# A change to a kernel

A Trainium2 kernel in raw Bass. Each change is traced through the code before it is run; then its result is given, and at the end why.

## The inputs

From the reference program:

~~~python
kernel_name = 'mk_gnn_resnorm_d1_gnn_r8_220b8f'
_drawn_inputs = setup_inputs
def setup_inputs(seed: int=0):
    np.random.seed(seed)
    _w = jnp.asarray
    def _rec_inputs():
        import jax
        import jax.numpy as jnp
        _gk = jax.random.key(seed)
        x = -0.0005121 + 1.001 * jax.random.normal(jax.random.fold_in(_gk, 1), (6250, 64), jnp.float32)
        _s = jax.random.randint(jax.random.fold_in(_gk, 2), (100000,), 0, 6250, jnp.int32)
        _d = jax.random.randint(jax.random.fold_in(_gk, 3), (100000,), 0, 6250, jnp.int32)
        _loop = jnp.arange(6250, dtype=jnp.int32)
        src = jnp.concatenate([_s, _d, _loop])
        dst = jnp.concatenate([_d, _s, _loop])
        _o = jnp.argsort(dst, stable=True)
        src = src[_o]
        dst = dst[_o]
        edge_attr_64 = -8.16379e-05 + 0.999858 * jax.random.normal(jax.random.fold_in(_gk, 11), (206250, 64), jnp.float32)
        return (x, src, dst, edge_attr_64)
    x, src, dst, edge_attr_64 = _rec_inputs()
    def _L0_gnn_setup():
        import jax, jax.numpy as jnp
        import numpy as np
        N = 6250
        EG = 200000
        IN = 64
        OUT = 64
        H = 4
        D = OUT // H
        key = jax.random.key(seed)
        ks = jax.random.split(key, 12)
        s = 1.0 / np.sqrt(IN)
        return {'x': jax.random.normal(ks[0], (N, IN), jnp.float32), 'edge_attr': jax.random.normal(ks[1], (EG, IN), jnp.float32), 'edge_index': jax.random.randint(ks[2], (2, EG), 0, N, jnp.int32), 'Wq': jax.random.uniform(ks[3], (OUT, IN), jnp.float32, -s, s), 'bq': jax.random.uniform(ks[4], (OUT,), jnp.float32, -s, s), 'Wk': jax.random.uniform(ks[5], (OUT, IN), jnp.float32, -s, s), 'bk': jax.random.uniform(ks[6], (OUT,), jnp.float32, -s, s), 'We': jax.random.uniform(ks[7], (OUT, IN), jnp.float32, -s, s), 'be': jax.random.uniform(ks[8], (OUT,), jnp.float32, -s, s), 'Wv': jax.random.uniform(ks[9], (OUT, IN), jnp.float32, -s, s), 'bv': jax.random.uniform(ks[10], (OUT,), jnp.float32, -s, s)}
    _L0_gnn_all = _L0_gnn_setup()
    _L0_gnn_in = {k: v for k, v in _L0_gnn_all.items() if k in ('Wq', 'bq', 'Wk', 'bk', 'We', 'be', 'Wv', 'bv')}
    del _L0_gnn_all
    return {'x': x, 'src': src, 'dst': dst, 'edge_attr_64': edge_attr_64, 'L0_gnn_Wq': _L0_gnn_in['Wq'], 'L0_gnn_bq': _L0_gnn_in['bq'], 'L0_gnn_Wk': _L0_gnn_in['Wk'], 'L0_gnn_bk': _L0_gnn_in['bk'], 'L0_gnn_We': _L0_gnn_in['We'], 'L0_gnn_be': _L0_gnn_in['be'], 'L0_gnn_Wv': _L0_gnn_in['Wv'], 'L0_gnn_bv': _L0_gnn_in['bv']}
def setup_inputs(seed=0):
    import zlib
    import numpy as np
    out = dict(_drawn_inputs(seed))
    spreads = {}
    factors = {'L0_gnn_bq': 2.919}
    for name, (base, spread) in spreads.items():
        noise = np.random.default_rng([zlib.crc32(name.encode()), seed]).standard_normal(out[name].shape)
        drawn = base * np.exp(spread * noise) if base else spread * noise
        out[name] = jnp.asarray(drawn.astype(out[name].dtype))
    for name, factor in factors.items():
        out[name] = (out[name] * factor).astype(out[name].dtype)
    return out
~~~

## The kernel

This version passes the check below. Parts that the changes do not touch are left out, as marked.

~~~python
from contextlib import ExitStack
import concourse.bass as bass
from concourse import mybir
F32 = mybir.dt.float32
BF16 = mybir.dt.bfloat16
I32 = mybir.dt.int32
ALU = mybir.AluOpType
ACT = mybir.ActivationFunctionType
AX_X = mybir.AxisListType.X
ds = bass.ds
P = 128
N = 6250
E = 206250
F = 64
H = 4
D = F // H
CLIP = 5.0
EPS = 1e-5
W = 64
T = 8
PAIRS = T // 2
TILES = -(-E // P)
G = -(-TILES // T)
LAST_PAIRS = (TILES - (G - 1) * T + 1) // 2
SLOTS = 4
EARLY = 2
ITERS = (G - 1) // SLOTS
NT = -(-N // P)
NPAD = NT * P
PASSES = -(-NPAD // W)
# ... lines 31 to 36 stand in the diff
def gnn_kernel(nc, xT, x_by_node, w_kvq, We_t, be_row, src_tab, dst_tab, dst_first, attr, out):
    ctx = ExitStack()
    with ctx:
        def sb(name, shape, dt):
            return ctx.enter_context(nc.sbuf_tensor(name, shape, dt))
        def ps(name, shape, dt):
            return ctx.enter_context(nc.psum_tensor(name, shape, dt))
        def sem(name):
            return ctx.enter_context(nc.semaphore(name))
        kv_table = nc.dram_tensor("kv_table", [NPAD, 2 * F], F32, kind="Internal").ap()
        q_table = nc.dram_tensor("q_table", [NPAD, 3 * F], BF16, kind="Internal").ap()
        xT_sb = sb("xT_sb", [P, NPAD], F32)
        w_sb = sb("w_sb", [P, 3 * F], F32)
        kv_stage = sb("kv_stage", [P, NT, 2 * F], F32)
        q_stage = sb("q_stage", [P, NT, 3, F], BF16)
        q_rest = sb("q_rest", [P, 2, CH, F], F32)
        acc = sb("acc", [F, NPAD], F32)
        src_sb = sb("src_sb", [P, GPAD * T], I32)
        dst_i = sb("dst_i", [P, G, T], I32)
        dst_rel = sb("dst_rel", [P, G, T], F32)
        first_i = sb("first_i", [P, G], I32)
        base_f = sb("base_f", [P, G], F32)
        base_i = sb("base_i", [P, G], I32)
        limits = sb("limits", [P, 2], F32)
        limits_all = sb("limits_all", [P, 2], F32)
        flags = sb("flags", [P, 4], F32)
# ... lines 63 to 68 stand in the diff
        idx = sb("idx", [P, SLOTS, T], I32)
        kv = sb("kv", [P, SLOTS, T, 2 * F], F32)
        attr_sb = sb("attr_sb", [P, SLOTS, PAIRS * P], F32)
        q_win = sb("q_win", [P, SLOTS, 2, 3, F], BF16)
        onehot = sb("onehot", [P, 2, T, W], F32)
        onehot_t = sb("onehot_t", [P, PAIRS, P], BF16)
        kq = sb("kq", [P, T, F], F32)
        kqe = sb("kqe", [P, T, F], F32)
        score = sb("score", [P, T * H], F32)
        score_c = sb("score_c", [P, T * H], F32)
# ... lines 79 to 87 stand in the diff
        rstd = sb("rstd", [P, NT], F32)
        ee_ps = [ps(f"ee_ps{i}", [P, T, F], F32) for i in range(2)]
        qe_ps = [ps(f"qe_ps{i}", [P, T, F], F32) for i in range(2)]
        oht_ps = ps("oht_ps", [P, PAIRS, P], F32)
        sum_ps = ps("sum_ps", [P, 4, P], F32)
        iota_bank = ps("iota_bank", [P, 512], F32)
        exp_bank = ps("exp_bank", [P, T, F], F32)
        iota_ps = iota_bank[:, 0:W]
        p_ps = exp_bank[:].rearrange("p a b -> p (a b)")[:, 0:T * H]
        kv_banks = [ee_ps[0], ee_ps[1], qe_ps[0], qe_ps[1]]
# ... lines 98 to 118 stand in the diff
        q_part1 = sem("q_part1")
        q_staged = sem("q_staged")
        kv_stored = sem("kv_stored")
        q_stored = sem("q_stored")
# ... lines 123 to 133 stand in the diff
        rstd_made = sem("rstd_made")
        y_done = sem("y_done")
        y_stored = sem("y_stored")
        attr_loaded = [sem(f"attr_loaded{j}") for j in range(SLOTS)]
        q_loaded = [sem(f"q_loaded{j}") for j in range(SLOTS)]
        kv_gathered = [sem(f"kv_gathered{j}") for j in range(SLOTS)]
        slot_ready = sem("slot_ready")
        gathers_begun = sem("gathers_begun")
        onehot_made = sem("onehot_made")
        ee_made = sem("ee_made")
        onehot_turned = sem("onehot_turned")
        onehot_t_made = sem("onehot_t_made")
        qe_made = sem("qe_made")
        kq_made = sem("kq_made")
        kqe_made = sem("kqe_made")
        score_summed = sem("score_summed")
        score_clipped = sem("score_clipped")
        exp_made = sem("exp_made")
        msg_made = sem("msg_made")
        sums_made = sem("sums_made")
        acc_added = sem("acc_added")
        window_moved = sem("window_moved")
        pass_sems = range(attr_loaded[0].num, window_moved.num + 1)
        assert len(pass_sems) == 3 * SLOTS + 16
        def pairs_of(g):
            return LAST_PAIRS if isinstance(g, int) and g == G - 1 else PAIRS
        def gather(pool, g, slot):
            for t in range(2 * pairs_of(g)):
                pool.indirect_dma_start(
                    out=kv[:, slot, t, :], out_offset=None, in_=kv_table,
                    in_offset=bass.IndirectOffsetOnAxis(ap=idx[:, slot, t:t + 1], axis=0))\
                    .then_inc(kv_gathered[slot], 16)
        def copy_indices(dve, g, slot):
            return dve.tensor_copy(idx[:, slot, :], src_sb[:, ds(g * T, T)])
        with nc.Block() as block:
            @block.sync
            def _(sp):
                sp.dma_start(w_sb[:, :], w_kvq).then_inc(w_loaded, 16)
# ... lines 172 to 184 stand in the diff
                                 q_stage[:, c * CH:(c + 1) * CH, :, :]).then_inc(q_stored, 16)
                sp.wait_ge(we_loaded, 16 * 3)
                sp.wait_ge(acc_loaded, 16)
# ... lines 188 to 193 stand in the diff
                pool.memset(ones[:, :], 1.0).then_inc(consts_zeroed, 1)
                pool.memset(ident[:, :], 0.0).then_inc(ident_zeroed, 1)
                pool.wait_ge(ident_zeroed, 1)
                pool.affine_select(out=ident[:, :], in_=ident[:, :], compare_op=ALU.not_equal, fill=1.0,
                                   base=0, pattern=[[-1, P]], channel_multiplier=1).then_inc(ident_set, 1)
# ... lines 199 to 224 stand in the diff
                        pe.wait_ge(q_rested, c - 1)
                    for k in range(CH):
                        t = c * CH + k
                        mm = pe.matmul(bank(q_banks[c % 2], 512)[:, k * F:(k + 1) * F],
                                       xT_sb[:, t * P:(t + 1) * P], w_sb[:, 2 * F:3 * F], start=True, stop=True)
# ... lines 230 to 270 stand in the diff
                base_b = base_f[:, :].unsqueeze(2).to_broadcast([P, G, T])
                dve.tensor_tensor(dst_rel[:, :, :], dst_i[:, :, :], base_b, ALU.subtract).then_inc(dst_step, 1)
                dve.wait_ge(dst_step, 3)
# ... lines 274 to 288 stand in the diff
                dve.tensor_scalar(flags[:, 1:2], limits_all[:, 1:2], 0.0, None, ALU.is_gt).then_inc(dst_step, 1)
                dve.wait_ge(dst_step, 5)
                dve.tensor_tensor(flags[:, 2:3], flags[:, 0:1], flags[:, 1:2], ALU.max).then_inc(dst_step, 1)
                dve.wait_ge(dst_step, 6)
                dve.tensor_scalar(flags[:, 3:4], flags[:, 2:3], -1.0, 1.0, ALU.mult, ALU.add).then_inc(dst_step, 1)
                dve.tensor_scalar(passes_i[:, :], flags[:, 2:3], float(PASSES - 1), 1.0, ALU.mult, ALU.add)\
                   .then_inc(dst_step, 1)
                dve.wait_ge(dst_step, 8)
                dve.tensor_scalar(base_i[:, :], base_f[:, :], flags[:, 3:4], None, ALU.mult).then_inc(dst_step, 1)
                dve.scalar_tensor_tensor(out=dst_rel[:, :, :], in0=base_b, scalar=flags[:, 2:3],
                                         in1=dst_rel[:, :, :], op0=ALU.mult, op1=ALU.add).then_inc(dst_step, 1)
                dve.wait_ge(dst_step, 10)
        passes = nc.values_load(passes_i[0:1, 0:1], min_val=1, max_val=PASSES)
        with nc.Fori(0, passes) as this_pass:
            with nc.Block() as block:
                @block.sync
                def _(sp):
                    def load(g, slot):
                        n = pairs_of(g) * P
                        sp.dma_start(attr_sb[:, slot, 0:n], attr[ds(g, 1), :, 0:n].rearrange("o p n -> (o p) n"))\
                          .then_inc(attr_loaded[slot], 16)
                        base = sp.value_load(base_i[0:1, ds(g, 1)], min_val=0, max_val=BASE_MAX)
                        rows = q_table[ds(base, W), :].rearrange("n (s f) -> n s f", s=3)
                        sp.dma_start(q_win[0:W, slot, 0, :, :], rows).then_inc(q_loaded[slot], 16)
                        sp.dma_start(q_win[W:2 * W, slot, 1, :, :], rows).then_inc(q_loaded[slot], 16)
                    def load_next(g, slot):
                        sp.wait_ge(ee_made, g - SLOTS + 1)
                        sp.wait_ge(qe_made, g - SLOTS + 1)
                        load(g, slot)
                    for j in range(SLOTS):
                        load(j, j)
                    with sp.Fori(0, ITERS - 1) as i:
                        for j in range(SLOTS):
                            load_next(i * SLOTS + (SLOTS + j), j)
                    for g in range(ITERS * SLOTS, G):
                        load_next(g, g % SLOTS)
                @block.gpsimd
                def _(pool):
                    def gather_next(g, slot):
                        pool.wait_ge(slot_ready, g - SLOTS + 1)
                        pool.sem_inc(gathers_begun, 1)
                        gather(pool, g, slot)
                    with pool.If(this_pass > 0):
                        for g in range(EARLY):
                            gather(pool, g, g)
                    for g in range(EARLY, SLOTS):
                        gather(pool, g, g)
                    with pool.Fori(0, ITERS - 1) as i:
                        for j in range(SLOTS):
                            gather_next(i * SLOTS + (SLOTS + j), j)
                    for g in range(ITERS * SLOTS, G):
                        gather_next(g, g % SLOTS)
                @block.tensor
                def _(pe):
                    def edges_and_onehot(g, slot, turn):
                        n = pairs_of(g)
                        pe.wait_ge(attr_loaded[slot], 16 * (turn + 1))
                        ee = bank(ee_ps[slot % 2], n * P)
                        pe.matmul(ee, ones[:, :], be_sb[:, 0:2 * n, :].rearrange("p t f -> p (t f)"),
                                  start=True, stop=False)
                        for k in range(n):
                            mm = pe.matmul(ee[:, k * P:(k + 1) * P], attr_sb[:, slot, k * P:(k + 1) * P],
                                           we_sb[:, :], start=False, stop=(k == n - 1))
                        mm.then_inc(ee_made, 1)
                        pe.wait_ge(onehot_made, g + 1)
                        for k in range(n):
                            mm = pe.transpose(oht_ps[:, k, :],
                                              onehot[:, slot % 2, 2 * k:2 * k + 2, :].rearrange("p t w -> p (t w)"),
                                              ident[:, :])
                        mm.then_inc(onehot_turned, 1)
                    def fetch_q(g, slot, turn):
# ... lines 360 to 362 left out
                        for k in range(n):
                            for s in range(3):
                                mm = pe.matmul(bank(qe_ps[slot % 2], n * P)[:, k * P:(k + 1) * P],
                                               onehot_t[:, k, :], q_win[:, slot, :, s, :],
                                               start=(s == 0), stop=(s == 2))
                        mm.then_inc(qe_made, 1)
                    def sum_messages(g, slot):
                        n = 2 * pairs_of(g)
                        pe.wait_ge(msg_made, g + 1)
                        for t in range(n):
                            mm = pe.matmul(sum_ps[0:F, slot % 2, 0:W], msg[:, slot % 2, t, :],
                                           onehot[:, slot % 2, t, :], start=(t == 0), stop=(t == n - 1))
                        mm.then_inc(sums_made, 1)
                    def step(g, slot, ahead, ahead_slot, ahead_turn):
                        if ahead is not None:
                            edges_and_onehot(ahead, ahead_slot, ahead_turn)
                        sum_messages(g, slot)
                        if ahead is not None:
                            fetch_q(ahead, ahead_slot, ahead_turn)
                    edges_and_onehot(0, 0, 0)
                    fetch_q(0, 0, 0)
                    with pe.Fori(0, ITERS) as i:
                        for j in range(SLOTS):
                            step(i * SLOTS + j, j, i * SLOTS + (j + 1), (j + 1) % SLOTS, i + (j + 1) // SLOTS)
                    for g in range(ITERS * SLOTS, G):
                        a = g + 1 if g + 1 < G else None
                        step(g, g % SLOTS, a, (g + 1) % SLOTS, (g + 1) // SLOTS)
                @block.scalar
                def _(act):
                    def keep_onehot(g):
                        n = pairs_of(g)
                        act.wait_ge(onehot_turned, g + 1)
                        act.copy(onehot_t[:, 0:n, :], oht_ps[:, 0:n, :]).then_inc(onehot_t_made, 1)
                    def step(g, ahead):
                        n = 2 * pairs_of(g) * H
                        act.wait_ge(score_clipped, g + 1)
                        act.activation(p_ps[:, 0:n], score_c[:, 0:n], ACT.Exp).then_inc(exp_made, 1)
                        if ahead is not None:
                            keep_onehot(ahead)
                    keep_onehot(0)
                    with act.Fori(0, ITERS) as i:
                        for j in range(SLOTS):
                            step(i * SLOTS + j, i * SLOTS + (j + 1))
                    for g in range(ITERS * SLOTS, G):
                        step(g, g + 1 if g + 1 < G else None)
                @block.vector
                def _(dve):
                    def make_onehot(g, slot):
                        n = 2 * pairs_of(g)
                        dve.tensor_tensor(onehot[:, slot % 2, 0:n, :],
                                          iota_ps.unsqueeze(1).to_broadcast([P, n, W]),
                                          dst_rel[:, ds(g, 1), 0:n].rearrange("p o t -> p (o t)")
                                          .unsqueeze(2).to_broadcast([P, n, W]),
                                          ALU.is_equal).then_inc(onehot_made, 1)
                    def step(g, slot, turn, ahead, next_indices):
                        n = 2 * pairs_of(g)
                        dve.wait_ge(kv_gathered[slot], 16 * T * (turn + 1) if n == T else 16 * (T * turn + n))
                        dve.wait_ge(qe_made, g + 1)
                        dve.tensor_tensor(kq[:, 0:n, :], kv[:, slot, 0:n, 0:F], qe_ps[slot % 2][:, 0:n, :],
                                          ALU.mult).then_inc(kq_made, 1)
                        dve.wait_ge(kq_made, g + 1)
                        dve.wait_ge(ee_made, g + 1)
                        dve.tensor_tensor(kqe[:, 0:n, :], kq[:, 0:n, :], ee_ps[slot % 2][:, 0:n, :],
                                          ALU.mult).then_inc(kqe_made, 1)
                        dve.wait_ge(kqe_made, g + 1)
                        dve.tensor_reduce(score[:, 0:n * H],
                                          kqe[:, 0:n, :].rearrange("p t (h d) -> p (t h) d", d=D),
                                          AX_X, ALU.add).then_inc(score_summed, 1)
                        dve.wait_ge(score_summed, g + 1)
                        dve.tensor_scalar(score_c[:, 0:n * H], score[:, 0:n * H], -CLIP, CLIP,
                                          ALU.max, ALU.min).then_inc(score_clipped, 1)
                        if ahead is not None:
                            make_onehot(ahead, (slot + 1) % SLOTS)
                        dve.wait_ge(exp_made, g + 1)
                        dve.tensor_tensor(msg[:, slot % 2, 0:n, :].rearrange("p t (h d) -> p t h d", d=D),
                                          kv[:, slot, 0:n, F:2 * F].rearrange("p t (h d) -> p t h d", d=D),
                                          p_ps[:, 0:n * H].rearrange("p (t h) -> p t h", h=H)
                                          .unsqueeze(3).to_broadcast([P, n, H, D]),
                                          ALU.mult).then_inc(msg_made, 1)
                        if next_indices is not None:
                            dve.wait_ge(msg_made, g + 1)
                            copy_indices(dve, next_indices, slot).then_inc(slot_ready, 1)
                        base = dve.value_load(base_i[0:1, ds(g, 1)], min_val=0, max_val=BASE_MAX)
                        nodes = ds(base, W)
                        dve.wait_ge(sums_made, g + 1)
                        dve.tensor_tensor(acc[:, nodes], acc[:, nodes], sum_ps[0:F, slot % 2, 0:W],
                                          ALU.add).then_inc(acc_added, 1)
                        dve.wait_ge(acc_added, g + 1)
                    make_onehot(0, 0)
# ... lines 452 to 463 stand in the diff
            h_banks = [bank(b, CH * F).rearrange("p (t f) -> p t f", f=F) for b in (
                ee_ps[0], ee_ps[1], qe_ps[0], qe_ps[1], oht_ps, sum_ps, exp_bank)]
            assert len(h_banks) == CHUNKS
            @block.tensor
# ... lines 468 to 498 stand in the diff
                    dve.tensor_reduce(var[:, cols], sq_sb[:, c % 2, :, :], AX_X, ALU.add).then_inc(var_summed, 1)
# ... lines 500 to 517 stand in the diff
                    cols = slice(c * CH, (c + 1) * CH)
                    sp.wait_ge(y_done, c + 1)
                    sp.dma_start(out[:, cols, :], y_sb[:, cols, :]).then_inc(y_stored, 16)
                sp.wait_ge(y_stored, 16 * CHUNKS)
def kernel(x, src, dst, edge_attr_64, L0_gnn_Wq, L0_gnn_bq, L0_gnn_Wk, L0_gnn_bk, L0_gnn_We, L0_gnn_be,
           L0_gnn_Wv, L0_gnn_bv):
    import numpy as np
    import concourse.bacc as bacc
    from concourse.bass_utils import run_bass_kernel_spmd
    x, src, dst, edge_attr = (np.asarray(a) for a in (x, src, dst, edge_attr_64))
    Wq, bq, Wk, bk, We, be, Wv, bv = (np.asarray(a) for a in (
        L0_gnn_Wq, L0_gnn_bq, L0_gnn_Wk, L0_gnn_bk, L0_gnn_We, L0_gnn_be, L0_gnn_Wv, L0_gnn_bv))
    x_padded = np.zeros((NPAD, F), x.dtype)
    x_padded[:N] = x
    x_by_node = np.ascontiguousarray(x_padded.T)
    xT = np.ascontiguousarray(x_padded.reshape(P, NT, F).transpose(2, 1, 0)).reshape(F, NPAD)
    w_kvq = np.zeros((P, 3 * F), Wk.dtype)
    w_kvq[:F] = np.concatenate([Wk.T, Wv.T, Wq.T], 1)
    w_kvq[F] = np.concatenate([bk, bv, bq])
    def by_tile(a, fill, groups):
        padded = np.full(groups * T * P, fill, a.dtype)
        padded[:E] = a
        return np.ascontiguousarray(padded.reshape(groups * T, P).T)
    src_tab = by_tile(src, 0, GPAD)
    dst_tab = by_tile(dst, N, G).reshape(P, G, T)
    dst_first = np.ascontiguousarray(np.broadcast_to(dst[::T * P][None, :], (P, G)))
    attr = np.zeros((G * T * P, F), edge_attr.dtype)
    attr[:E] = edge_attr
    attr = np.ascontiguousarray(attr.reshape(G, PAIRS, 2, P, F).transpose(0, 2, 4, 1, 3)).reshape(G, 2 * F, PAIRS * P)
    arrays = {
        "xT": xT, "x_by_node": x_by_node, "w_kvq": w_kvq, "We_t": np.ascontiguousarray(We.T),
        "be_row": np.ascontiguousarray(be[None, :]), "src_tab": src_tab, "dst_tab": dst_tab,
        "dst_first": dst_first, "attr": attr,
# ... lines 551 to 554 left out
    out = nc.dram_tensor("out", (P, NT, F), F32, kind="ExternalOutput").ap()
    gnn_kernel(nc, *args, out)
    r = run_bass_kernel_spmd(nc, [arrays], core_ids=[0])
    return r.results[0]["out"].reshape(NPAD, F)[:N]
~~~

## The check

Each version is built for the chip and then run in the instruction-level simulator with its race detector on. The run must end, and the outputs must be finite and agree with the reference within bounds. A version can fail by a data race, a semaphore race, a deadlock, NaN or inf, wrong values, a read of memory that it has not written, or a refusal by the build. The simulator fills memory that was never written with NaN and refuses most reads of bytes that still belong to an earlier tile. The race detector takes semaphore waits and drains, with what follows from them, as order. Queue order serves between TensorE's matmuls and transposes, except in the row-tile case below; on another engine it does not order a compute instruction's write after an earlier compute instruction's read, whatever the distance. It also counts as data races, when nothing orders them, two engines on one PSUM bank and 32-partition quadrant, reads included; two matmuls from different row tiles of one tiling mode into one bank and quadrant; and two Pool instructions in which different Q7 cores both read or both write the same 16 partitions, the cores being counted from each operand's start partition. A wait on an engine's compute instruction covers its earlier compute instructions. Most reads of SBUF or PSUM bytes last written under another tensor's name are refused, padding included.

## Change 1, to the kernel above

~~~diff
--- before.py
+++ after.py
@@ -31,6 +31,7 @@
 BASE_MAX = NPAD - W
 CH = 7
 CHUNKS = NT // CH
+DVE_ONES = 4
 GPAD = (ITERS + 2) * SLOTS
 assert CHUNKS * CH == NT and PASSES * W == NPAD and N < NPAD
 assert ITERS * SLOTS < G <= GPAD and TILES % 2 == 0
@@ -63,6 +64,9 @@
         passes_i = sb("passes_i", [P, 1], I32)
         iota_i = sb("iota_i", [P, W], I32)
         ident = sb("ident", [P, P], F32)
+        center = sb("center", [F, F], F32)
+        zero = sb("zero", [P, 1], F32)
+        zero_exp = sb("zero_exp", [P, 1], F32)
         ones = sb("ones", [P, P], F32)
         be_sb = sb("be_sb", [P, T, F], F32)
         we_sb = sb("we_sb", [P, 2 * F], F32)
@@ -79,9 +83,6 @@
         msg = sb("msg", [P, 2, T, F], F32)
         sq_sb = sb("sq_sb", [P, 2, CH, F], F32)
         y_sb = sb("y_sb", [P, NT, F], F32)
-        c_sb = sb("c_sb", [P, NT, F], F32)
-        h_sum = sb("h_sum", [P, NT], F32)
-        neg_mean = sb("neg_mean", [P, NT], F32)
         var = sb("var", [P, NT], F32)
         var_e = sb("var_e", [P, NT], F32)
         std = sb("std", [P, NT], F32)
@@ -98,21 +99,27 @@
         q_banks = [oht_ps, sum_ps]
         def bank(b, n):
             return b[:].rearrange("p a b -> p (a b)")[:, 0:n]
+        def kv_part(c, half):
+            n = 4 if half == 0 else CH - 4
+            return bank(kv_banks[2 * (c % 2) + half], n * 2 * F).rearrange("p (t f) -> p t f", f=2 * F)
         w_loaded = sem("w_loaded")
         x_loaded = [sem(f"x_loaded{i}") for i in range(CHUNKS)]
         dst_loaded = sem("dst_loaded")
         src_loaded = sem("src_loaded")
         we_loaded = sem("we_loaded")
         acc_loaded = sem("acc_loaded")
-        ones_set = sem("ones_set")
+        ones_set = [sem("ones_set_dve"), sem("ones_set_pool")]
+        zero_set = sem("zero_set")
+        exp_warmed = sem("exp_warmed")
+        center_set = sem("center_set")
         idx_set = sem("idx_set")
         consts_zeroed = sem("consts_zeroed")
         ident_zeroed = sem("ident_zeroed")
         ident_set = sem("ident_set")
         iota_set = sem("iota_set")
         wq_scaled = sem("wq_scaled")
-        kv_computed = sem("kv_computed")
-        kv_staged = sem("kv_staged")
+        kv_computed = [sem("kv_computed_a"), sem("kv_computed_b")]
+        kv_staged = [sem("kv_staged_act"), sem("kv_staged_dve")]
         q_computed = sem("q_computed")
         q_part0 = sem("q_part0")
         q_rested = sem("q_rested")
@@ -123,11 +130,9 @@
         dst_step = sem("dst_step")
         limits_set = sem("limits_set")
         limits_joined = sem("limits_joined")
-        h_turned = sem("h_turned")
-        h_summed = sem("h_summed")
-        mean_made = sem("mean_made")
         h_centered = sem("h_centered")
         squared = sem("squared")
+        sqrt_warmed = sem("sqrt_warmed")
         var_summed = sem("var_summed")
         eps_added = sem("eps_added")
         std_rooted = sem("std_rooted")
@@ -172,13 +177,21 @@
                 for c in range(CHUNKS):
                     cols = slice(c * CH * P, (c + 1) * CH * P)
                     sp.dma_start(xT_sb[0:F, cols], xT[:, cols]).then_inc(x_loaded[c], 16)
+                sp.dma_start(src_sb[:, :], src_tab).then_inc(src_loaded, 16)
                 kv_rows = kv_table.rearrange("(p t) f -> p t f", t=NT)
                 q_rows = q_table.rearrange("(p t) (s f) -> p t s f", t=NT, s=3)
                 for c in range(CHUNKS):
-                    sp.wait_ge(kv_staged, 2 * (c + 1))
+                    sp.wait_ge(kv_staged[0], c + 1)
+                    sp.wait_ge(kv_staged[1], c + 1)
                     sp.dma_start(kv_rows[:, c * CH:(c + 1) * CH, :],
                                  kv_stage[:, c * CH:(c + 1) * CH, :]).then_inc(kv_stored, 16)
+                sp.dma_start(dst_i[:, :, :], dst_tab).then_inc(dst_loaded, 16)
+                sp.dma_start(first_i[:, :], dst_first).then_inc(dst_loaded, 16)
                 sp.dma_start(acc[:, :], x_by_node).then_inc(acc_loaded, 16)
+                sp.wait_ge(consts_zeroed, 4)
+                sp.dma_start(we_sb[0:F, 0:F], We_t).then_inc(we_loaded, 16)
+                sp.dma_start(we_sb[F:2 * F, F:2 * F], We_t).then_inc(we_loaded, 16)
+                sp.dma_start(be_sb[0:1, :, :], be_row.unsqueeze(1).to_broadcast([1, T, F])).then_inc(we_loaded, 16)
                 for c in range(CHUNKS):
                     sp.wait_ge(q_staged, c + 1)
                     sp.dma_start(q_rows[:, c * CH:(c + 1) * CH, :, :],
@@ -188,6 +201,8 @@
                 sp.wait_ge(q_stored, 16 * CHUNKS)
             @block.gpsimd
             def _(pool):
+                for c in range(DVE_ONES, CHUNKS):
+                    pool.memset(xT_sb[F:P, c * CH * P:(c + 1) * CH * P], 1.0).then_inc(ones_set[1], 1)
                 pool.memset(we_sb[:, :], 0.0).then_inc(consts_zeroed, 1)
                 pool.memset(be_sb[:, :, :], 0.0).then_inc(consts_zeroed, 1)
                 pool.memset(q_win[:, :, :, :, :], 0.0).then_inc(consts_zeroed, 1)
@@ -199,26 +214,32 @@
                 pool.iota(iota_i[:, :], pattern=[[1, W]], base=0, channel_multiplier=0).then_inc(iota_set, 1)
                 pool.wait_ge(idx_set, SLOTS)
                 pool.wait_ge(kv_stored, 16 * CHUNKS)
-                for g in range(EARLY):
+                for g in range(EARLY - 1):
                     gather(pool, g, g)
                 pool.wait_ge(limits_set, 2)
                 pool.partition_all_reduce(limits_all[:, :], limits[:, :], P,
                                           bass.bass_isa.ReduceOp.max).then_inc(limits_joined, 1)
+                gather(pool, EARLY - 1, EARLY - 1)
             @block.tensor
             def _(pe):
                 pe.wait_ge(w_loaded, 16)
                 for c in range(CHUNKS):
                     pe.wait_ge(x_loaded[c], 16)
-                    pe.wait_ge(ones_set, c + 1)
+                    if c < DVE_ONES:
+                        pe.wait_ge(ones_set[0], c + 1)
+                    else:
+                        pe.wait_ge(ones_set[1], c - DVE_ONES + 1)
                     if c >= 2:
-                        pe.wait_ge(kv_staged, 2 * (c - 1))
+                        pe.wait_ge(kv_staged[0], c - 1)
+                        pe.wait_ge(kv_staged[1], c - 1)
                     for k in range(CH):
                         t = c * CH + k
                         b = kv_banks[2 * (c % 2) + k // 4]
                         mm = pe.matmul(bank(b, 512)[:, (k % 4) * 2 * F:(k % 4 + 1) * 2 * F],
                                        xT_sb[:, t * P:(t + 1) * P], w_sb[:, 0:2 * F], start=True, stop=True)
-                        if k == 3 or k == CH - 1:
-                            mm.then_inc(kv_computed, 1)
+                        if k == 3:
+                            mm.then_inc(kv_computed[0], 1)
+                    mm.then_inc(kv_computed[1], 1)
                 pe.wait_ge(wq_scaled, 1)
                 for c in range(CHUNKS):
                     if c >= 2:
@@ -230,41 +251,40 @@
                     mm.then_inc(q_computed, 1)
             @block.scalar
             def _(act):
-                act.wait_ge(x_loaded[CHUNKS // 2], 16)
-                act.dma_start(src_sb[:, :], src_tab).then_inc(src_loaded, 16)
-                act.dma_start(dst_i[:, :, :], dst_tab).then_inc(dst_loaded, 16)
-                act.dma_start(first_i[:, :], dst_first).then_inc(dst_loaded, 16)
-                act.wait_ge(consts_zeroed, 4)
-                act.dma_start(we_sb[0:F, 0:F], We_t).then_inc(we_loaded, 16)
-                act.dma_start(we_sb[F:2 * F, F:2 * F], We_t).then_inc(we_loaded, 16)
-                act.dma_start(be_sb[0:1, :, :], be_row.unsqueeze(1).to_broadcast([1, T, F])).then_inc(we_loaded, 16)
-                for c in range(CHUNKS):
-                    for half, n in ((0, 4), (1, CH - 4)):
-                        act.wait_ge(kv_computed, 2 * c + half + 1)
-                        a = c * CH + 4 * half
-                        act.copy(kv_stage[:, a:a + n, :],
-                                 bank(kv_banks[2 * (c % 2) + half], n * 2 * F)
-                                 .rearrange("p (t f) -> p t f", f=2 * F)).then_inc(kv_staged, 1)
-                for c in range(CHUNKS):
-                    cols = slice(c * CH, (c + 1) * CH)
+                act.wait_ge(zero_set, 1)
+                act.activation(zero_exp[:, :], zero[:, :], ACT.Exp).then_inc(exp_warmed, 1)
+                for c in range(CHUNKS):
+                    act.wait_ge(kv_computed[0], c + 1)
+                    act.copy(kv_stage[:, c * CH:c * CH + 4, :], kv_part(c, 0)).then_inc(kv_staged[0], 1)
+                def second_part(c):
+                    act.wait_ge(q_rested, c + 1)
+                    act.copy(q_stage[:, c * CH:(c + 1) * CH, 1, :], q_rest[:, c % 2, :, :]).then_inc(q_part1, 1)
+                for c in range(CHUNKS):
                     act.wait_ge(q_computed, c + 1)
-                    act.copy(q_stage[:, cols, 0, :], bank(q_banks[c % 2], CH * F)
+                    act.copy(q_stage[:, c * CH:(c + 1) * CH, 0, :], bank(q_banks[c % 2], CH * F)
                              .rearrange("p (t f) -> p t f", f=F)).then_inc(q_part0, 1)
-                    act.wait_ge(q_rested, c + 1)
-                    act.copy(q_stage[:, cols, 1, :], q_rest[:, c % 2, :, :]).then_inc(q_part1, 1)
+                    if c >= 1:
+                        second_part(c - 1)
+                second_part(CHUNKS - 1)
             @block.vector
             def _(dve):
-                for c in range(CHUNKS):
-                    dve.memset(xT_sb[F:P, c * CH * P:(c + 1) * CH * P], 1.0).then_inc(ones_set, 1)
+                dve.memset(zero[:, :], 0.0).then_inc(zero_set, 1)
+                for c in range(DVE_ONES):
+                    dve.memset(xT_sb[F:P, c * CH * P:(c + 1) * CH * P], 1.0).then_inc(ones_set[0], 1)
                 dve.wait_ge(w_loaded, 16)
                 dve.tensor_scalar(w_sb[:, 2 * F:3 * F], w_sb[:, 2 * F:3 * F], float(D) ** -0.5, None,
                                   ALU.mult).then_inc(wq_scaled, 1)
+                for c in range(CHUNKS):
+                    dve.wait_ge(kv_computed[1], c + 1)
+                    dve.tensor_copy(kv_stage[:, c * CH + 4:(c + 1) * CH, :], kv_part(c, 1)).then_inc(kv_staged[1], 1)
+                dve.wait_ge(src_loaded, 16)
+                for j in range(SLOTS):
+                    copy_indices(dve, j, j).then_inc(idx_set, 1)
                 dve.wait_ge(iota_set, 1)
                 dve.tensor_copy(iota_ps, iota_i[:, :]).then_inc(dst_step, 1)
                 dve.wait_ge(ident_set, 1)
-                dve.wait_ge(src_loaded, 16)
-                for j in range(SLOTS):
-                    copy_indices(dve, j, j).then_inc(idx_set, 1)
+                dve.tensor_scalar(center[:, :], ident[0:F, 0:F], -1.0 / F, None, ALU.add).then_inc(center_set, 1)
+                dve.wait_ge(center_set, 1)
                 dve.wait_ge(dst_loaded, 32)
                 dve.tensor_scalar(base_f[:, :], first_i[:, :], float(BASE_MAX), None, ALU.min).then_inc(dst_step, 1)
                 dve.wait_ge(dst_step, 2)
@@ -274,15 +294,20 @@
                 rel = dst_rel[:, :, :].rearrange("p g t -> p (g t)")
                 dve.tensor_reduce(limits[:, 0:1], rel, AX_X, ALU.max).then_inc(limits_set, 1)
                 dve.tensor_reduce(limits[:, 1:2], rel, AX_X, ALU.min, negate=True).then_inc(limits_set, 1)
-                for c in range(CHUNKS):
-                    cols = slice(c * CH, (c + 1) * CH)
+                def third_part(c):
+                    dve.wait_ge(q_part1, c + 1)
+                    dve.tensor_tensor(q_stage[:, c * CH:(c + 1) * CH, 2, :], q_rest[:, c % 2, :, :],
+                                      q_stage[:, c * CH:(c + 1) * CH, 1, :], ALU.subtract).then_inc(q_staged, 1)
+                for c in range(CHUNKS):
                     dve.wait_ge(q_part0, c + 1)
+                    if c >= 2:
+                        dve.wait_ge(q_staged, c - 1)
                     dve.tensor_tensor(q_rest[:, c % 2, :, :],
                                       bank(q_banks[c % 2], CH * F).rearrange("p (t f) -> p t f", f=F),
-                                      q_stage[:, cols, 0, :], ALU.subtract).then_inc(q_rested, 1)
-                    dve.wait_ge(q_part1, c + 1)
-                    dve.tensor_tensor(q_stage[:, cols, 2, :], q_rest[:, c % 2, :, :],
-                                      q_stage[:, cols, 1, :], ALU.subtract).then_inc(q_staged, 1)
+                                      q_stage[:, c * CH:(c + 1) * CH, 0, :], ALU.subtract).then_inc(q_rested, 1)
+                    if c >= 1:
+                        third_part(c - 1)
+                third_part(CHUNKS - 1)
                 dve.wait_ge(limits_joined, 1)
                 dve.tensor_scalar(flags[:, 0:1], limits_all[:, 0:1], float(W - 1), None, ALU.is_gt)\
                    .then_inc(dst_step, 1)
@@ -452,12 +477,16 @@
                     with dve.Fori(0, ITERS) as i:
                         for j in range(SLOTS):
                             step(i * SLOTS + j, j, i, i * SLOTS + (j + 1), i * SLOTS + (SLOTS + j))
-                    for g in range(ITERS * SLOTS, G):
-                        step(g, g % SLOTS, g // SLOTS, g + 1 if g + 1 < G else None, None)
+                    for g in range(ITERS * SLOTS, G - 1):
+                        step(g, g % SLOTS, g // SLOTS, g + 1, None)
+                    last_slot = (G - 1) % SLOTS
                     dve.tensor_scalar(iota_ps, iota_ps, float(W), None, ALU.add).then_inc(window_moved, 1)
+                    for j in range(SLOTS):
+                        if j != last_slot:
+                            copy_indices(dve, j, j).then_inc(window_moved, 1)
+                    step(G - 1, last_slot, (G - 1) // SLOTS, None, None)
+                    copy_indices(dve, last_slot, last_slot).then_inc(window_moved, 1)
                     dve.tensor_scalar(base_i[:, :], base_i[:, :], float(W), None, ALU.add).then_inc(window_moved, 1)
-                    for j in range(SLOTS):
-                        copy_indices(dve, j, j).then_inc(window_moved, 1)
                     dve.wait_ge(window_moved, 2 + SLOTS)
             nc.all_engine_barrier(sems_to_clear=pass_sems)
         with nc.Block() as block:
@@ -468,31 +497,34 @@
             def _(pe):
                 for c in range(CHUNKS):
                     for k in range(CH):
-                        mm = pe.transpose(h_banks[c][:, k, :], acc[:, c * CH + k:NPAD:NT], ident[0:F, 0:F])
-                    mm.then_inc(h_turned, 1)
+                        mm = pe.matmul(h_banks[c][:, k, :], acc[:, c * CH + k:NPAD:NT], center[:, :],
+                                       start=True, stop=True)
+                    mm.then_inc(h_centered, 1)
             @block.scalar
             def _(act):
-                for c in range(CHUNKS):
+                def root(c):
                     cols = slice(c * CH, (c + 1) * CH)
+                    act.wait_ge(eps_added, c + 1)
+                    act.activation(std[:, cols], var_e[:, cols], ACT.Sqrt).then_inc(std_rooted, 1)
+                act.activation(zero_exp[:, :], zero[:, :], ACT.Sqrt).then_inc(sqrt_warmed, 1)
+                for c in range(CHUNKS):
                     act.wait_ge(h_centered, c + 1)
                     if c >= 2:
                         act.wait_ge(var_summed, c - 1)
-                    act.activation(sq_sb[:, c % 2, :, :], c_sb[:, cols, :], ACT.Square).then_inc(squared, 1)
-                    act.wait_ge(eps_added, c + 1)
-                    act.activation(std[:, cols], var_e[:, cols], ACT.Sqrt).then_inc(std_rooted, 1)
+                    act.activation(sq_sb[:, c % 2, :, :], h_banks[c], ACT.Square).then_inc(squared, 1)
+                    if c >= 1:
+                        root(c - 1)
+                root(CHUNKS - 1)
             @block.vector
             def _(dve):
-                def center(c):
+                def scale(c):
                     cols = slice(c * CH, (c + 1) * CH)
-                    dve.wait_ge(h_turned, c + 1)
-                    dve.tensor_reduce(h_sum[:, cols], h_banks[c], AX_X, ALU.add).then_inc(h_summed, 1)
-                    dve.wait_ge(h_summed, c + 1)
-                    dve.tensor_scalar(neg_mean[:, cols], h_sum[:, cols], -1.0 / F, None, ALU.mult).then_inc(mean_made, 1)
-                    dve.wait_ge(mean_made, c + 1)
-                    dve.tensor_tensor(c_sb[:, cols, :], h_banks[c],
-                                      neg_mean[:, cols].unsqueeze(2).to_broadcast([P, CH, F]),
-                                      ALU.add).then_inc(h_centered, 1)
-                center(0)
+                    dve.wait_ge(std_rooted, c + 1)
+                    dve.reciprocal(rstd[:, cols], std[:, cols]).then_inc(rstd_made, 1)
+                    dve.wait_ge(rstd_made, c + 1)
+                    dve.tensor_tensor(y_sb[:, cols, :], h_banks[c],
+                                      rstd[:, cols].unsqueeze(2).to_broadcast([P, CH, F]),
+                                      ALU.mult).then_inc(y_done, 1)
                 for c in range(CHUNKS):
                     cols = slice(c * CH, (c + 1) * CH)
                     dve.wait_ge(squared, c + 1)
@@ -500,18 +532,9 @@
                     dve.wait_ge(var_summed, c + 1)
                     dve.tensor_scalar(var_e[:, cols], var[:, cols], 1.0 / F, EPS, ALU.mult, ALU.add)\
                        .then_inc(eps_added, 1)
-                    if c + 1 < CHUNKS:
-                        center(c + 1)
-                    dve.wait_ge(std_rooted, c + 1)
-                    dve.reciprocal(rstd[:, cols], std[:, cols]).then_inc(rstd_made, 1)
-            @block.gpsimd
-            def _(pool):
-                for c in range(CHUNKS):
-                    cols = slice(c * CH, (c + 1) * CH)
-                    pool.wait_ge(rstd_made, c + 1)
-                    pool.tensor_tensor(y_sb[:, cols, :], c_sb[:, cols, :],
-                                       rstd[:, cols].unsqueeze(2).to_broadcast([P, CH, F]),
-                                       ALU.mult).then_inc(y_done, 1)
+                    if c >= 1:
+                        scale(c - 1)
+                scale(CHUNKS - 1)
             @block.sync
             def _(sp):
                 for c in range(CHUNKS):
~~~

### Trace

1. Hunks in order.
- `DVE_ONES = 4`; new SBUF `center`, `zero`, `zero_exp`; `c_sb`, `h_sum`, `neg_mean` removed.
- `kv_part(c, half)` views of `kv_banks`.
- `ones_set`, `kv_computed`, `kv_staged` become pairs; new `zero_set`, `exp_warmed`, `center_set`, `sqrt_warmed`.
- SP takes the `src_sb`, `dst_i`, `first_i`, `we_sb`, `be_sb` loads from ACT.
- Pool: ones of chunks 4..6; one early gather moves after `partition_all_reduce`.
- PE: waits and increments on the split semaphores.
- ACT: warm-up Exp into `zero_exp`, half 0 of the kv staging, `second_part` one chunk late.
- DVE: `zero`, ones of chunks 0..3, half 1 of the kv staging, `center`.
- DVE: `third_part` one chunk late, new `q_staged` wait.
- DVE pass tail: window shift and index copies move before the last step.
- Final block: matmul with `center`, warm-up Sqrt into `zero_exp`, `root` and `scale` late, Pool block removed.

2. Sizes. TILES = 1612, G = 202, LAST_PAIRS = 2, ITERS = 50, GPAD = 208, NT = 49, CHUNKS = 7, last_slot = 201 % 4 = 1. SBUF shrinks by `c_sb`; the three new tensors are small. No space question arises.

3. Ones rows. DVE writes `xT_sb[64:128]` for chunks 0..3, Pool for 4..6; the DMAs write rows 0..63. PE waits `ones_set[0] >= c+1` for c < 4, then `ones_set[1] >= 1, 2, 3`. Can two Pool memsets clash across Q7 cores? The three ones memsets share start partition 64, so each core takes the same partitions, in disjoint columns. The following memsets write other tensors. Can `ones_set[1] >= 1` be met by the wrong increment? All three come from one queue, and each chunk's value matches its memset.

4. kv staging. Chunk c uses banks 2(c%2) (k 0..3) and 2(c%2)+1 (k 4..6). ACT reads half 0 after `kv_computed[0] >= c+1` while PE writes the other bank. DVE reads half 1 after `kv_computed[1] >= c+1`; ACT and DVE are on different banks. PE at c = 2 waits both `kv_staged` at 1 before reusing banks 0 and 1; at c = 6 it waits both at 5, covering chunk 4. SP waits both at c+1 before storing rows c*7..c*7+6. Each semaphore has one producer. Cycle? DVE does memsets, the `w_sb` scale (columns 128..191, PE reads 0..127 meanwhile), then the copies; none waits on anything later in PE.

5. SP order. `dst_loaded` DMAs issue after the seven kv stores, which need only `kv_staged`. DVE's `wait_ge(dst_loaded, 32)` comes after its kv copies. `src_loaded` is issued early. `consts_zeroed >= 4` precedes the `we_sb` and `be_sb` loads, as it did on ACT. SP's later `wait_ge(we_loaded, 48)` remains. Pool's gathers wait `idx_set >= 4` and `kv_stored >= 112`; the moved gather comes after the same waits.

6. q split. c = 0: ACT copies part 0, DVE forms `q_rest[0]`. c = 1: ACT part 0, then `second_part(0)` waits `q_rested >= 1`; DVE forms `q_rest[1]`, then `third_part(0)` waits `q_part1 >= 1`. c = 2: DVE overwrites `q_rest[0]`, last read by ACT's `second_part(0)` and its own `third_part(0)`; `wait_ge(q_staged, 1)` covers the latter, and that instruction followed `q_part1 >= 1`. ACT's c = 2 copy waits `q_computed >= 3`; PE needs `q_rested >= 1`, already given. Bank c%2: PE write, ACT read after `q_computed`, DVE read after `q_part0`, PE rewrite after `q_rested >= c-1`. The last trip ends with `second_part(6)`, `third_part(6)`, `q_staged` = 7.

7. `center` = I − 1/64, written after `ident_set`, waited on `center_set`. The matmul has K = 64 features, M = 49-strided 128 nodes, N = 64: out = accᵀ·center, each row minus its mean. `start=True` per matmul into disjoint columns of one bank clears bits only, nothing accumulates. All operands start at partition 0, one row tile.

8. Final block pipeline. ACT `Square(c)` reads `h_banks[c]` after `h_centered >= c+1`; DVE `scale(c)` reads the same bank after `std_rooted >= c+1`, which follows `eps_added`, `var_summed`, `squared`. Seven distinct banks, so `Square(c+1)` and `scale(c)` do not collide. `sq_sb` reuse waits `var_summed >= c-1`. ACT c = 1: Square, then `root(0)` needs `eps_added >= 1`, which needs only `squared >= 1`. No cycle. `tensor_tensor` has one PSUM input. The waits lost with Pool's block (`rstd_made`) reappear in `scale`.

9. `zero_exp` is written by the Exp in the first block and by the Sqrt in the last; `exp_warmed` is never waited on. Later ACT instructions are waited on (`kv_staged[0]`), which covers the Exp, and `all_engine_barrier` stands between the two. `zero` is read after `zero_set`.

10. Pass tail, `iota_ps`. Step 200 runs `make_onehot(201, 1)`, reading `iota_ps`, incrementing `onehot_made` to 202. The in-place add now follows step 200. Is that read ordered before the write? After it, step 200 issues the `msg` product (`msg_made` 201), waits `sums_made >= 201`, and PE's `sum_messages(200)` waited `msg_made >= 201`, a wait on a later DVE instruction. `wait_ge(acc_added, 201)` covers it directly as well. Does step 201 read `iota_ps`? `ahead` is None, so no.

11. Pass tail, `idx`. Copies into slots 0, 2, 3 now precede step 201. Their last gathers are groups 200, 198, 199. Step 200 waited `kv_gathered[0] >= 16*8*51`, the full count; steps 198 and 199 waited slots 2 and 3 at 16*8*50, also full. The earlier DVE writes of those slots (inside the loop, indices up to 203) are covered by `acc_added`. Slot 1's gather of group 201 (4 DMAs) may still be reading `idx[:, 1]`, and that slot is skipped. Its copy comes after step 201, which waited `16*(8*50+4)`.

12. `base_i` add comes last: DVE's `value_load` in step 201 precedes the `acc_added` wait; SP's load for group 201 precedes its `q_win` DMAs, which reach DVE through `qe_made >= 202` (the wait in `fetch_q` is among lines left out, unchanged). `window_moved` counts 1 + 3 + 1 + 1 = 6 = 2 + SLOTS. `pass_sems` lies after the new semaphores and keeps 28 members.

13. Bank neighbours. `iota_bank` is touched by DVE alone. `oht_ps`/`sum_ps`/`exp_bank` as `h_banks` follow the barrier. ACT's last read of `ee_ps[0]` in the first block reaches PE through `q_computed`/`q_rested` chains: DVE's `q_rested` follows ACT's `q_part0`, later than all ACT kv copies, and PE waited `q_rested >= 5`, also later than DVE's copies.

14. Weighing. No certain fault is found. The riskiest new accesses are the early `idx` copies, closed by `if j != last_slot` with the full `kv_gathered` waits, and the `q_rest` overwrite, closed by `dve.wait_ge(q_staged, c - 1)`. Residual doubt sits on the Pool memsets at start partition 64 and on the semaphore count. The version is expected to pass.

Verdict before the run: it passes the check (chance of passing: 72 in 100).

### Result

The version failed with a data race.

~~~text
RaceCondition: Serialization hazard (Pool instruction with Q7 core 0 writing SBUF partitions 64-79 then Pool instruction with Q7 core 4 writing SBUF partitions 64-79): the earlier instruction is Pool instruction #7 and engine Pool is only synchronized with Pool instructions through #4 when the current instruction issues; two Q7 cores both reading, or both writing, the same 16 SBUF partitions at the same time can corrupt data and hang the Pool engine (seen on trn2 hardware). Make the Pool engine wait for the earlier instruction's completion before it issues the current one.
Earlier instruction:
I-110 :  PL Memset out=[dt.float32@xT_sb_set+406784:[[6272, 64], [1, 896]]] mode=Const constant=1065353216  update:S[ones_set_pool]++1
Current instruction:
I-111 :  PL Memset out=[dt.float32@we_sb_set:[[128, 128], [1, 128]]] mode=Const constant=0  update:S[consts_zeroed]++1
~~~

## Trying a fix

The message names two Pool memsets. The earlier, I-110, starts at `xT_sb` offset 406784 = 64*6272 + 6*896: the chunk 6 ones, on partitions 64-127. Cores are counted from the operand's start partition, so core 0 writes 64-79. The current one, I-111, is the memset of `we_sb[:, :]` from partition 0, where core 4 writes 64-79. Different tensors do not help, because the clash is over partitions. Pool is synchronized only through its #4, short of #7. The change's new loop over `range(DVE_ONES, CHUNKS)` set it off. A repair can make Pool wait for all three ones memsets before its first full-height instruction. Waiting after the loop keeps Pool's share of the work; moving the loop later would only meet other full-height instructions. The other printed Pool memsets, `affine_select`, `iota` and all-reduce start at partition 0.

~~~diff
--- before.py
+++ after.py
@@ -204,4 +204,5 @@
                 for c in range(DVE_ONES, CHUNKS):
                     pool.memset(xT_sb[F:P, c * CH * P:(c + 1) * CH * P], 1.0).then_inc(ones_set[1], 1)
+                pool.wait_ge(ones_set[1], CHUNKS - DVE_ONES)
                 pool.memset(we_sb[:, :], 0.0).then_inc(consts_zeroed, 1)
                 pool.memset(be_sb[:, :, :], 0.0).then_inc(consts_zeroed, 1)
~~~

`CHUNKS - DVE_ONES` is 3, exactly the increments that Pool's three ones memsets give `ones_set[1]`, so the wait ends and covers every instruction that starts at partition 64. Those memsets wait on nothing, so no cycle forms, and PE's waits at 1, 2 and 3 are unaffected. No semaphore or space is added. The remaining risk is a fault hidden by this early one, in the pass tail or the late-chunk pipelines; the recounted waits there hold. Chance of passing: 88 in 100.

The patched version passed the check.

The run confirms that the wait closes the reported pair and that no further fault shows in the simulator; the patched version was not run on a chip. The patch cures the fault. It adds one completion wait and gives up only the overlap of the three ones memsets with Pool's later memsets. Pool's share of the ones is kept. The wait is not the only possible repair: giving the three memsets back to DVE would also remove the pair, but would take back that part of the change.

## Why change 1 failed

The deciding rule is the check's: two different Q7 cores may not both write the same 16 partitions unordered, whatever the tensor, and the cores are counted from each operand's start partition. In the original kernel the ones were DVE's and the Pool memsets all started at partition 0, so each group of 16 partitions kept one core.

The message reports that such a pair can corrupt data and hang the Pool engine, as seen on trn2. The Trainium skill's "GPSIMD Engine Reference" agrees that consecutive Pool instructions form no barrier between cores.

The trace in hindsight. Step 3 asked the right question and dropped it one instruction early. It compared the three ones memsets with each other (same start partition 64, correct), then closed with "The following memsets write other tensors." That assumed the Q7 rule concerns shared bytes, while the check's rule names partitions and no tensor.

Step 14 listed "the Pool memsets at start partition 64" as residual doubt without working out the pair formed with the next line, `we_sb[:, :]`.

The recounted numbers hold: G = 202, last_slot = 1, `kv_gathered` waits of 6528, 6400 and 6464, `window_moved` = 6, 28 `pass_sems`.

To carry over. When a change adds or moves a Pool compute instruction, compare the start partition of each operand with those of the other Pool compute instructions that no wait orders against it, whatever tensors they touch. Where two operands are both read or both written, their starts differ and their partition ranges overlap, the later instruction needs an order after the earlier one's completion, such as a completion wait.
